# A change to a kernel

A Trainium2 kernel in raw Bass. Each change is traced through the code before it is run; then its result is given, and at the end why.

## The inputs

The reference program's inputs, by name, type and shape:

~~~text
x: float32 [64, 64, 128]
ctx_1024: float32 [64, 64, 128]
g_xattn: float32 [2]
g_ffn: float32 [2]
L0_xattn_Wq: float32 [128, 128]
L0_xattn_Wk: float32 [128, 128]
L0_xattn_Wv: float32 [128, 128]
L0_xattn_Wo: float32 [128, 128]
L0_ffn_ln1_w: float32 [2, 128]
L0_ffn_ln1_b: float32 [2, 128]
L0_ffn_ln2_w: float32 [2, 128]
L0_ffn_ln2_b: float32 [2, 128]
L0_ffn_wq: float32 [2, 128, 128]
L0_ffn_wk: float32 [2, 128, 128]
L0_ffn_wv: float32 [2, 128, 128]
L0_ffn_wo: float32 [2, 128, 128]
L0_ffn_bq: float32 [2, 128]
L0_ffn_bk: float32 [2, 128]
L0_ffn_bv: float32 [2, 128]
L0_ffn_bo: float32 [2, 128]
L0_ffn_gate_w: float32 [2, 128, 8]
L0_ffn_gate_b: float32 [2, 8]
L0_ffn_e_w1: float32 [2, 8, 128, 512]
L0_ffn_e_b1: float32 [2, 8, 512]
L0_ffn_e_w2: float32 [2, 8, 512, 128]
L0_ffn_e_b2: float32 [2, 8, 128]
L1_xattn_Wi_w: float32 [8, 384]
L1_xattn_Wi_b: float32 [8]
L1_xattn_Wf_w: float32 [8, 384]
L1_xattn_Wf_b: float32 [8]
L1_xattn_gn_w: float32 [128]
L1_xattn_gn_b: float32 [128]
L1_ffn_weight_int8: int8 [128, 128]
L1_ffn_weight_scale: float32 [128, 1]
L1_ffn_bias: float32 [128]
~~~

## The kernel

This version passes the check below. Parts that the changes do not touch are left out, as marked.

~~~python
from contextlib import ExitStack
import concourse.bass as bass
from concourse import mybir
P = 128
NSEQ, SEQ, D = 64, 64, 128
TOK = NSEQ * SEQ
NT = TOK // P
SPT = P // SEQ
HEADS, HD = 16, 8
MH, MHD = 8, 16
NE, DFF = 8, 512
CH = DFF // P
BLK = 512
NB = TOK // BLK
SUB = BLK // P
# ... lines 16 to 27 left out
ITEMS = 2 * NSEQ
QUAD = 4
QN = QUAD * SEQ
NQUAD = (ITEMS + (QUAD - 1) * NE) // QUAD
PLACES = QUAD * NQUAD
EPS = 1e-5
# ... lines 34 to 43 left out
AXX = mybir.AxisListType.X
def seen(eng, sem, value):
    if isinstance(value, int) and value <= 0:
        return
    eng.wait_ge(sem, value)
def capped(value, most):
    return min(value, most) if isinstance(value, int) else value
def arrived(t, par, each):
    return (t - par) * (each // 2) + each
def pipeline(eng, steps, n=NT, unroll=4):
    last = max(step[0] for step in steps)
    head = (last + unroll) // unroll * unroll
    def call(step, t, k):
        step[1](t, k % 2, *(k % buffers for buffers in step[2:]))
    for i in range(head):
        for step in steps:
            if i >= step[0]:
                call(step, i - step[0], i - step[0])
    with eng.Fori(head // unroll, n // unroll, 1) as turn:
        i0 = turn * unroll
        for u in range(unroll):
            for step in steps:
                call(step, i0 + (u - step[0]), u - step[0])
    for i in range(n // unroll * unroll, n + last):
        for step in steps:
            if 0 <= i - step[0] < n:
                call(step, i - step[0], i - step[0])
def build(nc, A, out):
    with ExitStack() as ctx:
        def sb(name, shape, dt=F32):
            return ctx.enter_context(nc.sbuf_tensor(name, shape, dt))
# ... lines 75 to 78 left out
        def tile(buf, t):
            return buf[:, bass.ds(t * P, P)]
        x_res = sb("x_res", [P, NT * D])
        inner_all = sb("inner_all", [P, TOK + QN])
        h_all = sb("h_all", [P, TOK + QN])
        inner, h_t = inner_all[:, 0:TOK], h_all[:, 0:TOK]
# ... lines 85 to 98 stand in the diff
        rows = sb("rows", [1, 1024])
        rowb = sb("rowb", [P, 5 * D + 20])
# ... lines 101 to 103 left out
        ident = sb("ident", [P, P])
        identb = sb("identb", [P, P], BF16)
        ones_row = sb("ones_row", [1, P])
# ... lines 107 to 109 left out
        kmask4 = sb("kmask4", [P, 4, SEQ])
# ... lines 111 to 120 left out
        before = sb("before", [NSEQ, NSEQ])
# ... lines 122 to 128 left out
        mean = sb("mean", [P, NT])
# ... lines 130 to 133 left out
        rstd = sb("rstd", [P, NT])
        xn = sb("xn", [P, 2, D])
        xcts = sb("xcts", [P, 2, 2, P])
# ... lines 137 to 143 stand in the diff
        km = kbd[:, :, :, :].rearrange("p b a n -> p b (a n)").rearrange("p b (s h k) -> p b s h k", s=SPT, h=8)
        vst = sb("vst", [P, VBUFS, SPT, HEADS // 2, 2, HD + 1])
        obias = sb("obias", [P, LAYERS, D])
        vbd16 = sb("vbd16", [P, 2, SPT, MH, MHD + 1])
        rowmax = sb("rowmax", [P, 2, HEADS])
        work = sb("work", [P, 2 * CH * BLK])
        wraw = work[:, 2048:2560].rearrange("p (k d) -> p k d", k=4)
        hx = work[:, 0:2 * BLK].rearrange("p (b n) -> p b n", b=2)
        onehot_b = work[:, :].rearrange("p (b j n) -> p b j n", b=4, n=P)
# ... lines 153 to 158 stand in the diff
        shifted = work[:, 0:2048].rearrange("p (b n) -> p b n", b=2)
        probs = work[:, 2048:4096].rearrange("p (b n) -> p b n", b=2)
# ... lines 161 to 163 left out
        probs_t = sb("probs_t", [P, 2, 1024])
        gels = probs_t[:, :, :]
# ... lines 166 to 171 stand in the diff
        first = sb("first", [P, NT])
        best1 = sb("best1", [P, NT])
# ... lines 174 to 206 left out
        row_from = sb("row_from", [P, NTURN], U32)
        xg = sb("xg", [P, XBUFS, D])
# ... lines 209 to 214 stand in the diff
        avec = cw
        maxes = cand
# ... lines 217 to 227 left out
        ps_t = psum("ps_t", 1024)
        ps_o = psum("ps_o", 512)
        ps_x = psum("ps_x", 512)
        ps_a = psum("ps_a", 512)
        ps_v = psum("ps_v", 512)
        x_d = nc.dram_tensor("x_rows", (TOK, D), F32, kind="Internal").ap()
        y_d = nc.dram_tensor("y_rows", (YROWS, D), F32, kind="Internal").ap()
        ps_s3 = ps_s[:, :].rearrange("p (r n) -> p r n", r=2)
        names = """x_loaded weights_loaded b2b_loaded ffn_w_loaded pool_const setup_t setup_copied dve_setup
        bn_done stat_link vare_ready std_ready rstd_ready xn_ready xt_ready xts_ready ctx_used
        scores_begun proj_ready k_ready qk_ready kbd_ready vbd_ready scores_ready max_ready shifted_ready probs_ready
        pt_ready pts_ready yt_ready yts_ready o_ready recip_ready y_ready outp_ready x_updated bias_added
# ... lines 240 to 247 stand in the diff
        S = {n: sem(n) for n in names.split()}
        ctx_loaded = [S["ctx0_loaded"], S["ctx1_loaded"]]
        dup_loaded = [S["dup0_loaded"], S["dup1_loaded"]]
        out_stored = [S["out0_stored"], S["out1_stored"]]
        xg_loaded = [S["xg0_loaded"], S["xg1_loaded"], S["xg2_loaded"], S["xg3_loaded"]]
        y_stored = [S["y0_stored"], S["y1_stored"], S["y2_stored"], S["y3_stored"]]
# ... lines 254 to 261 stand in the diff
        out_v = out.rearrange("(u v s) i d -> u (s i) v d", v=QT, s=SPT)
        CONSTS = []
        block = ctx.enter_context(nc.Block())
        ROUTE_EXP = 12
        ROUTE_COUNTS = ROUTE_EXP + 3
# ... lines 267 to 273 stand in the diff
        def vec(kind, l):
            c = 2 * kind + l
# ... lines 276 to 279 left out
        R_GNW, R_GNB, R_WS, R_B1, R_GB1, R_G, R_GB0 = 0, D, 2 * D, 3 * D, 4 * D, 4 * D + 8, 4 * D + 12
        R_BO, R_GI = 4 * D + 20, 6 * D + 20
# ... lines 282 to 285 left out
        for name, at in row_loads:
# ... lines 287 to 290 left out
            flat = ap.rearrange("a b -> (b a)") if len(ap.shape) == 2 else ap
# ... lines 292 to 311 left out
        def _(sp):
# ... lines 313 to 315 left out
            def ctx_load(base):
                def fn(t, par):
                    seen(sp, S["ctx_used"], base + t - 1)
                    sp.dma_start(ctx_in[:, par, :], ctx_v[bass.ds(t, 1), :, :].rearrange("a p d -> p (a d)")
                                 ).then_inc(ctx_loaded[par], 16)
                return fn
# ... lines 322 to 334 left out
            sp.wait_ge(S["xn_ready"], PRE0 + NT)
            sp.dma_start(x_d.rearrange("(t p) d -> p t d", p=P), h_t.rearrange("p (t d) -> p t d", d=D)
                         ).then_inc(S["xa_stored"], 16)
            def turn_store(t, par, slot_):
                sp.wait_ge(S["turn_y"], t + 1)
                sp.dma_start(y_d[bass.ds(t * TURN, TURN), :], ty[:, slot_, :]).then_inc(y_stored[slot_], 16)
# ... lines 341 to 347 stand in the diff
                sp.dma_start(out_v[bass.ds(t, 1), :, :, :].rearrange("a p v d -> p (a v) d"),
                             o3[:, par, :].rearrange("p (v d) -> p v d", v=QT)
                             ).then_inc(out_stored[par], 16)
            pipeline(sp, [(0, store)], NT // QT)
            for par in range(2):
                sp.wait_ge(out_stored[par], 16 * (NT // QT // 2))
        @block.gpsimd
        def _(pool):
            n = [0]
            def fresh(ins):
                n[0] += 1
                ins.then_inc(S["pool_const"], 1)
                pool.wait_ge(S["pool_const"], n[0])
# ... lines 361 to 379 left out
            def other_constants():
# ... lines 381 to 388 left out
                head_mask(kmask4, 4, MHD, SEQ, 4 * MHD)
                fresh(pool.memset(vmask16[:, :, :], 0.0))
# ... lines 391 to 397 stand in the diff
                        v = vbd16[half * 64:(half + 1) * 64, par, :, :, MHD:MHD + 1].rearrange(
                            "p s (n g) o -> p s n g o", g=2)[:, :, :, 1 - half, :]
# ... lines 400 to 484 left out
            def quad_rows(t, par):
                seen(pool, S["quad_hid"], t - 1)
                for g in range(QUAD):
                    q = pool.value_load(col_of[0:1, bass.ds(QUAD * t + g, 1)], min_val=0, max_val=TOK + QN - SEQ)
                    i = pool.tensor_copy(hs[:, par, g * SEQ:(g + 1) * SEQ], h_all[:, bass.ds(q, SEQ)])
# ... lines 490 to 511 stand in the diff
                pool.tensor_tensor(vbd16[:, par, :, :, 0:MHD].rearrange("p s h d -> p (s h) d"),
                                   ctx_dup[:, par, :, :].rearrange("p s (h d) -> p (s h) d", d=MHD),
                                   vmask16[:, :, :], ALU.mult).then_inc(S["vb16_ready"], 1)
            def adiag_step(t, par):
                seen(pool, S["a_ready"], t - 1)
# ... lines 517 to 534 stand in the diff
                pool.tensor_tensor(o3[:, par, :], o1[:, par, :], x_res[:, bass.ds(t * QW, QW)], ALU.add
                                   ).then_inc(S["o3_ready"], 1)
            pipeline(pool, [(0, finish)], NT // QT)
        @block.scalar
        def _(act):
            for dst, src in small_loads[N_WLOADS // 2:]:
                act.dma_start(dst, src).then_inc(S["weights_loaded"], 16)
            act.dma_start(b2b[:, :, :], A["L0_ffn_e_b2"][0:1, :, :].to_broadcast([P, NE, D])).then_inc(S["b2b_loaded"], 16)
            k = [0]
            def copied(dst, src):
                k[0] += 1
                act.wait_ge(S["setup_t"], k[0])
                nc.scalar.copy(dst, src).then_inc(S["setup_copied"], 1)
            copied(wx[:, :, :].rearrange("p a d -> p (a d)"), ps_s[:, 0:4 * D])
            copied(rowb[:, 512:532], ps_v[:, 0:20])
            act.wait_ge(S["setup_copied"], 2)
# ... lines 551 to 566 stand in the diff
                        i = nc.scalar.activation(xts[:, par, :], ps_x[:, 0:P], ACT.Identity,
                                                 bias=vec(vk + 1, l), scale=vec(vk, l))
                    i.then_inc(S["xts_ready"], 1)
                return fn
            def evac_qkv(base, l):
                def fn(t, par, slot):
                    act.wait_ge(S["proj_ready"], ATT[base] + t + 1)
                    seen(act, S["scores_ready"], ATT[base] + t - 1)
                    dst = kts[:, par, :, :].rearrange("p s k -> p (s k)")
                    if l is None:
                        nc.scalar.copy(dst, ps_a[:, P:2 * P]).then_inc(S["k_ready"], 1)
# ... lines 578 to 580 left out
                    if l is None:
                        nc.scalar.copy(qts[:, par, :], ps_a[:, 0:P]).then_inc(S["qk_ready"], 1)
# ... lines 583 to 585 left out
                    for g in range(2):
                        h_ = slice(64 * g, 64 * g + 64)
# ... lines 588 to 611 left out
            def pre_affine(g):
                act.wait_ge(S["pre_tr"], g + 1)
                seen(act, S["logits_ps"], g - 1)
                nc.scalar.activation(hx[:, g % 2, :], (ps_x, ps_a)[g % 2][:, :], ACT.Identity, bias=vec(3, 0),
                                     scale=vec(2, 0)).then_inc(S["pre_sb"], 1)
# ... lines 617 to 620 left out
            def turn_affine(t, par):
                act.wait_ge(S["turn_tr"], t + 1)
                nc.scalar.activation(txs[:, par, :], (ps_x, ps_a)[par][:, 0:TURN], ACT.Identity, bias=vec(3, 0),
                                     scale=vec(2, 0)).then_inc(S["turn_x"], 1)
# ... lines 625 to 668 left out
            act.wait_ge(S["ffn_w_loaded"], 16 * 4)
# ... lines 670 to 713 stand in the diff
            def unshift(t, par):
# ... lines 715 to 718 left out
            def evac_q8(t, par):
                act.wait_ge(S["q8t_ps"], t + 1)
                seen(act, S["acc8_ready"], t - 1)
                nc.scalar.copy(q8t[:, par, :], q8ps[par]).then_inc(S["q8t_ready"], 1)
            pipeline(act, [(3, evac_q8), (1, unshift)], NT // QT)
        @block.tensor
        def _(pe):
            pe.wait_ge(S["pool_const"], CONSTS[0])
            pe.wait_ge(S["weights_loaded"], 16 * N_WLOADS)
            def mm(o, a, b, start=True, stop=True):
                return nc.tensor.matmul(o, a, b, start=start, stop=stop, skip_group_check=True)
            for k in range(4):
                i = nc.tensor.transpose(ps_s[:, k * D:(k + 1) * D], wraw[:, k, :], ident[:, :])
            i.then_inc(S["setup_t"], 1)
            mm(ps_v[:, 0:20], ones_row[:, :], rows[:, 512:532]).then_inc(S["setup_t"], 1)
# ... lines 734 to 742 stand in the diff
                pe.wait_ge(S["setup_copied"], 4)
# ... lines 744 to 746 left out
                i.then_inc(S["setup_t"], 1)
# ... lines 748 to 754 stand in the diff
                def fn(t, par):
                    pe.wait_ge(S["xn_ready"], nbase + t + 1)
                    nc.tensor.transpose(ps_x[:, 0:P], xn[:, par, :], ident[:, :]).then_inc(S["xt_ready"], 1)
                return fn
            def project(base, l):
                w = (lambda k: wx[:, k, :]) if l is None else (lambda k: wself[:, l, k, :])
                def fn(t, par):
                    pe.wait_ge(S["xts_ready"], TB[base] + t + 1)
# ... lines 763 to 766 left out
                    for s in range(SPT):
                        for g in range(2):
                            at = 2 * P + s * SEQ
# ... lines 770 to 773 left out
            def scores(base, masked):
                def fn(t, par):
                    pe.wait_ge(S["kbd_ready"], ATT[base] + t + 1)
                    seen(pe, S["shifted_ready"], ATT[base] + t)
                    pe.sem_inc(S["scores_begun"], 1)
                    for s in range(SPT if masked else 0):
                        for r in range(2):
                            h_ = slice(64 * r, 64 * r + 64)
                            mm(ps_s3[64 * s:64 * s + 64, r, :], identb[h_, h_],
                               causal[h_, :, :].rearrange("p a b -> p (a b)"), True, False)
                    for s in range(SPT):
                        for r in range(2):
                            h_ = slice(64 * r, 64 * r + 64)
# ... lines 787 to 910 left out
            def quad_second(t, par):
# ... lines 912 to 917 left out
                i.then_inc(S["quad_out"], 1)
            pe.wait_ge(S["tables_ready"], 1)
            pipeline(pe, [(3, quad_second), (1, quad_hidden)], NQUAD, 2)
            pe.wait_ge(S["quad_added"], NQUAD)
            for b in range(NB):
                seen(pe, S["rows_added"], b - 1)
                for k in range(SUB):
# ... lines 925 to 937 stand in the diff
            pe.wait_ge(S["avec_ready"], 1)
            def decay_step(t, par):
                pe.wait_ge(S["adiag_ready"], t + 1)
# ... lines 941 to 943 left out
                mm(a, block_ones[:, :], adiag[:, par, :, :].rearrange("p a b -> p (a b)"), False, True
                   ).then_inc(S["a_ready"], 1)
            def scores16(t, par):
# ... lines 947 to 955 stand in the diff
                seen(pe, S["pts_ready"], ATT["m"] + t - 1)
# ... lines 957 to 959 left out
                i.then_inc(S["pt_ready"], 1)
# ... lines 961 to 972 stand in the diff
            nc.tensor.transpose(ps_a[0:1, 0:P], amax[:, :], ident[:, :]).then_inc(S["amrow_ps"], 1)
            pe.wait_ge(S["scale_ready"], 1)
            mm(ps_v[:, 0:1], ones_row[:, :], am1[:, 0:1]).then_inc(S["scale_ps"], 1)
# ... lines 976 to 990 left out
        def _(dve):
# ... lines 992 to 1000 left out
            def row_stats(k):
                n = [STAT_LINKS * k]
                def link(i):
                    n[0] += 1
                    i.then_inc(S["stat_link"], 1)
                    dve.wait_ge(S["stat_link"], n[0])
# ... lines 1007 to 1014 left out
                V.tensor_scalar(vare[:, :], var[:, :], EPS, None, ALU.add).then_inc(S["vare_ready"], 1)
                assert n[0] == STAT_LINKS * (k + 1)
                dve.wait_ge(S["std_ready"], k + 1)
                V.reciprocal(rstd[:, :], std[:, :]).then_inc(S["rstd_ready"], 1)
# ... lines 1019 to 1025 stand in the diff
                return fn
            def shift_step(base):
                def fn(t, par):
                    dve.wait_ge(S["scores_ready"], ATT[base] + t + 1)
                    s3 = ps_s[:, :].rearrange("p (h k) -> p h k", k=SEQ)
                    V.tensor_reduce(rowmax[:, par, :], s3, AXX, ALU.max).then_inc(S["max_ready"], 1)
                    dve.wait_ge(S["max_ready"], ATT[base] + t + 1)
                    V.tensor_tensor(shifted[:, par, :].rearrange("p (h k) -> p h k", k=SEQ), s3,
                                    rowmax[:, par, :].unsqueeze(2).to_broadcast([P, HEADS, SEQ]), ALU.subtract
                                    ).then_inc(S["shifted_ready"], 1)
                return fn
            def y_step(base):
                def fn(t, par):
                    dve.wait_ge(S["o_ready"], ATT[base] + t + 1)
                    o3_ = ps_o[:, 0:HEADS * (HD + 1)].rearrange("p (h d) -> p h d", h=HEADS)
                    V.reciprocal(recip[:, par, :].unsqueeze(2), o3_[:, :, HD:HD + 1]).then_inc(S["recip_ready"], 1)
                    dve.wait_ge(S["recip_ready"], ATT[base] + t + 1)
# ... lines 1043 to 1069 left out
            def best_two(rows_, n, l):
                k = [ROUTE_AT(l, 0)]
                def link(i):
                    k[0] += 1
                    i.then_inc(S["route_link"], 1)
                    dve.wait_ge(S["route_link"], k[0])
                r = slice(0, rows_)
                lg, c1, c2 = logits[r, 0:n, :], cw[r, 0:n, :], oneh[r, 0:n, :]
                def wide(v):
                    return v[r, 0:n].unsqueeze(2).to_broadcast([rows_, n, NE])
# ... lines 1080 to 1127 left out
                def link(i):
                    k[0] += 1
                    i.then_inc(S["slot_link"], 1)
                    dve.wait_ge(S["slot_link"], k[0])
# ... lines 1132 to 1245 left out
                def link(i):
                    k[0] += 1
                    i.then_inc(S["place_link"], 1)
                    dve.wait_ge(S["place_link"], k[0])
# ... lines 1250 to 1282 left out
            def add_quad(t, par):
                q = [dve.value_load(col_of[0:1, bass.ds(QUAD * t + g, 1)], min_val=0, max_val=TOK + QN - SEQ)
                     for g in range(QUAD)]
                dve.wait_ge(S["quad_out"], t + 1)
# ... lines 1287 to 1293 left out
            dve.wait_ge(S["quad_added"], NQUAD)
            for b in range(NB):
                dve.wait_ge(S["rows_ps"], b + 1)
                c = slice(b * BLK, (b + 1) * BLK)
                V.scalar_tensor_tensor(x_res[:, c], ps_s3[:, b % 2, :], tg[:, 2:3], x_res[:, c], ALU.mult, ALU.add
# ... lines 1299 to 1310 stand in the diff
            V.scalar_tensor_tensor(lsig[:, :, :], gf, 0.0, gtmp[:, :, :], ALU.min, ALU.subtract
                                   ).then_inc(S["gate_link"], 1)
            dve.wait_ge(S["csum_ps"], 1)
            V.tensor_copy(csum[:, :, :].rearrange("p t h -> p (t h)"), ps_v[:, 0:NT * MH]).then_inc(S["gate_link"], 1)
            dve.wait_ge(S["gate_link"], 3)
            V.tensor_tensor(avec[:, :, :], gi, csum[:, :, :], ALU.subtract).then_inc(S["avec_ready"], 1)
# ... lines 1317 to 1329 stand in the diff
                seen(dve, S["pt_ready"], ATT["m"] + t - 1)
# ... lines 1331 to 1337 stand in the diff
                    k[0] += 1
                    i.then_inc(S["gn_link"], 1)
# ... lines 1340 to 1376 stand in the diff
            V.tensor_reduce(xscale[:, 1:2], inner[:, :], AXX, ALU.max).then_inc(S["fin_link"], 1)
            dve.wait_ge(S["fin_link"], 2)
# ... lines 1379 to 1381 left out
            V.tensor_reduce(am1[:, 1:2], amrow[:, :], AXX, ALU.max).then_inc(S["fin_link"], 1)
            dve.wait_ge(S["fin_link"], 3)
            V.tensor_scalar(am1[:, 0:1], am1[:, 1:2], 1.0 / 127.0, EPS, ALU.mult, ALU.max).then_inc(S["scale_ready"], 1)
            dve.wait_ge(S["scale_ps"], 1)
            V.tensor_copy(xscale[:, 0:1], ps_v[:, 0:1]).then_inc(S["fin_link"], 1)
            dve.wait_ge(S["fin_link"], 4)
            V.reciprocal(xscale[:, 1:2], xscale[:, 0:1]).then_inc(S["fin_link"], 1)
# ... lines 1389 to 1426 left out
~~~

## The check

Each version is built for the chip and then run in the instruction-level simulator with its race detector on. The run must end, and the outputs must be finite and agree with the reference within bounds. A version can fail by a data race, a semaphore race, a deadlock, NaN or inf, wrong values, a read of memory that it has not written, or a refusal by the build. The simulator fills memory that was never written with NaN and refuses most reads of bytes that still belong to an earlier tile.

## Change 1, to the kernel above

~~~diff
--- before.py
+++ after.py
@@ -85,14 +85,13 @@
         w12 = sb("w12", [P, 2 * NE * DFF])
         w1 = w12[:, 0:NE * DFF].rearrange("p (e n) -> p e n", e=NE)
         w2 = w12[:, NE * DFF:2 * NE * DFF].rearrange("p (e c d) -> p e c d", e=NE, c=CH)
-        o_all = w12[:, 0:NT * MH * (MHD + 1)].rearrange("p (t h d) -> p t h d", t=NT, h=MH)
         wx = sb("wx", [P, 4, D])
         wself = sb("wself", [P, LAYERS, 4, D])
         gatew = sb("gatew", [P, LAYERS, NE])
         vecs = sb("vecs", [78, D])
         vec_t = sb("vec_t", [P, 78])
         wg_raw = sb("wg_raw", [2 * MH, 3, D])
-        wg_t = sb("wg_t", [P, 3, 2 * MH])
+        wg_t = sb("wg_t", [P, 2, 2 * MH])
         w8 = sb("w8", [P, D // 4], I32)
         w8f = sb("w8f", [P, D])
         w8t = sb("w8t", [P, D], BF16)
@@ -137,7 +136,6 @@
         xts, cts = xcts[:, :, 0, :], xcts[:, :, 1, :]
         ctx_in = sb("ctx_in", [P, 2, D])
         ctx_dup = sb("ctx_dup", [P, 2, SPT, D])
-        qbd = sb("qbd", [P, 2, 2, P])
         qts = sb("qts", [P, 2, P])
         kts = sb("kts", [P, 2, SPT, SEQ])
         kbd = sb("kbd", [P, 2, 8, P])
@@ -153,6 +151,8 @@
         tw1s = work[:, 0:2 * DFF].rearrange("p (b n) -> p b n", b=2)
         tw2s = work[:, 2 * DFF:6 * DFF].rearrange("p (b n) -> p b n", b=4)
         xw = work[:, 0:2 * BLK].rearrange("p (b n) -> p b n", b=2)
+        ctx4 = work[:, 2 * BLK:4 * BLK].rearrange("p (b a d) -> p b a d", b=2, a=SUB)
+        km16 = kbd[:, :, 0:4, :].rearrange("p b a n -> p b (a n)").rearrange("p b (s h k) -> p b s h k", s=SPT, h=4)
         txs = work[:, 6 * DFF:6 * DFF + 2 * TURN].rearrange("p (b n) -> p b n", b=2)
         ty = work[:, 7 * DFF:7 * DFF + XBUFS * D].rearrange("p (b n) -> p b n", b=XBUFS)
         y_first, y_second = h_all[:, 0:TOK], w12[:, 0:TOK]
@@ -166,6 +166,7 @@
         onehot_a = probs_t[:, :, 0:COLS * NTURN].rearrange("p b (j n) -> p b j n", n=NTURN)
         recip = sb("recip", [P, 2, HEADS])
         y = sb("y", [P, 2, D])
+        squares = y
         yts = sb("yts", [P, 2, P])
         logits = sb("logits", [P, NT, NE])
         cand = sb("cand", [P, NT, NE])
@@ -209,6 +210,8 @@
         tb1s = sb("tb1s", [P, XBUFS, CH])
         tb2s = sb("tb2s", [P, XBUFS, D])
         gates = sb("gates", [P, NT, 2 * MH])
+        norm_col = sb("norm_col", [P, NT, MH])
+        head_sum = sb("head_sum", [P, 2, MH])
         gtmp = oneh
         lsig = logits
         csum = sb("csum", [P, NT, MH])
@@ -240,8 +243,8 @@
         pre_tr pre_sb logits_ps logits_sb route_link route_exp mask_ready rank_ps slot_link onehots_ready inv_used rows_known xa_stored turn_tr turn_x turn_w1 turn_w2 turn_hid turn_gelu turn_out turn_y first_added xg0_loaded xg1_loaded xg2_loaded xg3_loaded y0_stored y1_stored y2_stored y3_stored in0_loaded in1_loaded in2_loaded in3_loaded hmean_ready seqlog_ready
         place_ps place_link tables_ready w1s_ready w2s_ready hs_ready quad_hid quad_gelu quad_out quad_added
         rows_ps rows_added
-        gates_ps gates_sb xct_stored gate_link gexp_ready gln_ready
-        csum_ps avec_ready adiag_ready a_ready d_ready ctil_ready qcopy_ready o_stored negmd_ready emd_ready
+        xg_tr cg_tr xg_sb cg_sb gates_ps gates_sb gate_link gexp_ready gln_ready
+        csum_ps avec_ready adiag_ready a_ready d_ready ctil_ready qcopy_ready col_ready sum_ready cent_ready sqsum_ready gained negmd_ready emd_ready
         vb16_ready gn_link square_ready gve_ready gstd_ready fin_link qb_ready amax_ready amrow_ps
         amrow_done scale_ps scale_ready q8_ready q8t_ps q8t_ready acc8_ready o1_ready o3_ready xb_ready
         ctx0_loaded ctx1_loaded dup0_loaded dup1_loaded out0_stored out1_stored """
@@ -254,8 +257,10 @@
         in_loaded = [S["in0_loaded"], S["in1_loaded"], S["in2_loaded"], S["in3_loaded"]]
         CROSS, NORM0, SELF0, PRE0, SELF1, PRE1, MLSTM, NORM1 = (k * NT for k in range(8))
         ATT = {"x": 0, 0: NT, 1: 2 * NT, "m": 3 * NT}
-        TB = {"x": 0, 0: NT, 1: 2 * NT, "m": 3 * NT}
+        TB = {"x": 0, 0: NT, 1: 2 * NT}
         UPD = {"x": 0, 0: NT, 1: 4 * NT, "m": 5 * NT}
+        NCHUNK = 4
+        CHUNK = NT // NCHUNK
         x_v = A["x"].rearrange("(t s) i d -> (s i) t d", s=SPT)
         ctx_v = A["ctx_1024"].rearrange("(t s) i d -> t (s i) d", s=SPT)
         ctxd_v = A["ctx_1024"].rearrange("(t s) i d -> t i s d", s=SPT)
@@ -267,7 +272,6 @@
         ROUTE_LINKS = (ROUTE_EXP + 3, ROUTE_COUNTS + 6)
         STAT_LINKS = 6
         PLACE_TABLES = 14
-        GN_CENTRED = 7
         def ROUTE_AT(l, k):
             return sum(ROUTE_LINKS[:l]) + k
         q8ps = [bank[:, :].bitcast(BF16)[:, 0:QW] for bank in (ps_x, ps_a)]
@@ -341,7 +345,13 @@
             pipeline(sp, [(0, turn_store, XBUFS)], NTURN)
             sp.wait_ge(S["x_updated"], UPD[0] + NT + 2 * NT)
             expert_load(1)
-            pipeline(sp, [(0, ctx_load(NT))])
+            def group_load(g):
+                seen(sp, S["cg_tr"], g - 1)
+                sp.dma_start(ctx4[:, g % 2, :, :], ctx_v[g * SUB:(g + 1) * SUB, :, :].rearrange("a p d -> p a d")
+                             ).then_inc(ctx_loaded[g % 2], 16)
+            sp.wait_ge(S["quad_out"], NQUAD)
+            for g in range(NB):
+                group_load(g)
             pipeline(sp, [(0, dup_load)])
             def store(t, par):
                 sp.wait_ge(S["o3_ready"], t + 1)
@@ -391,7 +401,6 @@
                 v = vmask16[:, :, :].rearrange("p (n g) d -> p n g d", g=2)
                 for half in range(2):
                     fresh(pool.memset(v[half * 64:(half + 1) * 64, :, half, :], 1.0))
-                fresh(pool.memset(qbd[:, :, :, :], 0.0))
                 fresh(pool.memset(vbd16[:, :, :, :, :], 1.0))
                 for half in range(2):
                     for par in range(2):
@@ -490,22 +499,9 @@
                 i.then_inc(S["hs_ready"], 1)
             pool.wait_ge(S["pre_sb"], 2 * NB)
             pipeline(pool, [(0, quad_rows), (1, second_weights)], NQUAD, 2)
-            def store_xct(t, par):
-                pool.wait_ge(S["xts_ready"], TB["m"] + t + 1)
-                for g in range(SPT):
-                    for r in range(2):
-                        to, at = slice(64 * g, 64 * g + 64), slice(64 * r, 64 * r + 64)
-                        pool.tensor_copy(h_t[to, bass.ds(t * P + r * SEQ, SEQ)], xts[at, par, g * SEQ:(g + 1) * SEQ])
-                        i = pool.tensor_copy(inner[to, bass.ds(t * P + r * SEQ, SEQ)],
-                                             cts[at, par, g * SEQ:(g + 1) * SEQ])
-                i.then_inc(S["xct_stored"], 1)
-            def kbd16_step(t, par):
+            def query_copy(t, par):
                 seen(pool, S["scores_ready"], ATT["m"] + t - 1)
-                for r in range(2):
-                    i = pool.tensor_tensor(kbd[:, par, 2 * r:2 * r + 2, :].rearrange("p a (b k) -> p (a b) k", k=SEQ),
-                                           inner[:, bass.ds(t * P + r * SEQ, SEQ)].unsqueeze(1).to_broadcast([P, 4, SEQ]),
-                                           kmask4[:, :, :], ALU.mult)
-                i.then_inc(S["kbd_ready"], 1)
+                pool.tensor_copy(qts[:, par, :], h_t[:, bass.ds(t * P, P)]).then_inc(S["qcopy_ready"], 1)
             def vbd16_step(t, par):
                 pool.wait_ge(dup_loaded[par], arrived(t, par, 32))
                 seen(pool, S["o_ready"], ATT["m"] + t - 1)
@@ -517,18 +513,19 @@
                 pool.tensor_tensor(adiag[:, par, :, :],
                                    avec[:, bass.ds(t, 1), :].rearrange("p a h -> p (a h)").unsqueeze(2).to_broadcast([P, MH, SEQ]),
                                    delta[:, :, :], ALU.mult).then_inc(S["adiag_ready"], 1)
-            pipeline(pool, [(2, store_xct)])
-            pool.wait_ge(S["xct_stored"], NT)
+            def gain(t, par):
+                pool.wait_ge(S["square_ready"], t + 1)
+                pool.tensor_tensor(tile(h_t, t), tile(h_t, t), rowb[:, R_GNW:R_GNW + D], ALU.mult
+                                   ).then_inc(S["gained"], 1)
+            pool.wait_ge(S["xg_sb"], NB)
             pool.wait_ge(S["avec_ready"], 1)
-            pipeline(pool, [(6, vbd16_step), (2, kbd16_step), (0, adiag_step)])
+            pipeline(pool, [(6, vbd16_step), (2, query_copy), (0, adiag_step), (10, gain)])
             x3 = x_res[:, :].rearrange("p (t d) -> p t d", d=D)
-            pool.wait_ge(S["xn_ready"], MLSTM + NT)
-            pool.tensor_tensor(x3, x3, rowb[:, R_GNB:R_GNB + D].unsqueeze(1).to_broadcast([P, NT, D]), ALU.add
-                               ).then_inc(S["xb_ready"], 1)
             pool.wait_ge(S["xn_ready"], NORM1 + NT)
+            pool.wait_ge(S["xb_ready"], NB)
             pool.tensor_tensor(x3, x3, rowb[:, R_B1:R_B1 + D].unsqueeze(1).to_broadcast([P, NT, D]), ALU.add
                                ).then_inc(S["xb_ready"], 1)
-            pool.wait_ge(S["xb_ready"], 2)
+            pool.wait_ge(S["xb_ready"], NB + 1)
             def finish(t, par):
                 pool.wait_ge(S["o1_ready"], t + 1)
                 seen(pool, out_stored[par], arrived(t, par, 16) - 16)
@@ -551,16 +548,13 @@
             nc.scalar.activation(tg[:, :], rowb[:, R_G:R_G + 4], ACT.Tanh).then_inc(S["setup_copied"], 1)
             def late_setup():
                 copied(vec_t[:, :], ps_t[:, 0:78])
-                copied(wg_t[:, :, :].rearrange("p a d -> p (a d)"), ps_o[:, 0:48])
+                copied(wg_t[:, :, :].rearrange("p a d -> p (a d)"), ps_o[:, 0:32])
                 copied(rowb[:, 0:512], ps_a[:, 0:512])
                 copied(w8t[:, :], ps_x[:, 0:P])
                 copied(obias[:, :, :].rearrange("p l d -> p (l d)"), ps_t[:, 0:2 * D])
             def evac_t(base, l, vk, both):
                 def fn(t, par):
                     act.wait_ge(S["xt_ready"], TB[base] + t + 1)
-                    if base == "m":
-                        seen(act, S["gates_ps"], t - 1)
-                        seen(act, S["xct_stored"], t - 1)
                     if vk is None:
                         i = nc.scalar.copy(xcts[:, par, :, :].rearrange("p a k -> p (a k)"), ps_x[:, 0:2 * P])
                     else:
@@ -670,44 +664,43 @@
             act.wait_ge(S["tables_ready"], 1)
             pipeline(act, [(2, quad_gelu), (0, first_weights)], NQUAD, 2)
             row_std(6)
-            pipeline(act, [(1, evac_t("m", None, None, True))])
+            for g in range(NB):
+                act.wait_ge(S["cg_tr"], g + 1)
+                nc.scalar.copy(inner[:, g * BLK:(g + 1) * BLK], (ps_o, ps_v)[g % 2][:, :]).then_inc(S["cg_sb"], 1)
+                act.wait_ge(S["xg_tr"], g + 1)
+                nc.scalar.copy(h_t[:, g * BLK:(g + 1) * BLK], (ps_x, ps_a)[g % 2][:, :]).then_inc(S["xg_sb"], 1)
             act.wait_ge(S["gate_link"], 1)
             nc.scalar.activation(gtmp[:, :, :], gtmp[:, :, :], ACT.Exp).then_inc(S["gexp_ready"], 1)
             act.wait_ge(S["gexp_ready"], 1)
             nc.scalar.activation(gtmp[:, :, :], gtmp[:, :, :], ACT.Ln, bias=1.0).then_inc(S["gln_ready"], 1)
-            def query_copy(t, par):
-                if isinstance(t, int) and t == 0:
-                    act.wait_ge(S["xct_stored"], NT)
+            def keys(t, par):
                 seen(act, S["scores_ready"], ATT["m"] + t - 1)
-                for g in range(SPT):
-                    rows_ = slice(64 * g, 64 * g + 64)
-                    i = nc.scalar.copy(qbd[rows_, par, :, SEQ * g:SEQ * g + SEQ],
-                                       h_t[rows_, bass.ds(t * P, P)].rearrange("p (r k) -> p r k", r=2))
-                i.then_inc(S["qcopy_ready"], 1)
+                for h in range(4):
+                    i = nc.scalar.activation(km16[:, par, :, h, :], inner[:, bass.ds(t * P, P)].rearrange("p (s k) -> p s k", s=SPT),
+                                             ACT.Copy, scale=kmask4[:, h, 0:1])
+                i.then_inc(S["kbd_ready"], 1)
             def decay_exp(t, par):
                 act.wait_ge(S["shifted_ready"], ATT["m"] + t + 1)
                 seen(act, S["ctil_ready"], t - 1)
                 nc.scalar.activation(probs[:, par, 0:512], shifted[:, par, 0:512], ACT.Exp).then_inc(S["d_ready"], 1)
             def evac_ctil(t, par):
                 act.wait_ge(S["pt_ready"], ATT["m"] + t + 1)
-                seen(act, S["o_ready"], ATT["m"] + t - 1)
                 nc.scalar.copy(probs_t[:, par, 0:512], (ps_a, ps_x)[par][:, :]).then_inc(S["pts_ready"], 1)
-            def store_o(t, par):
+            def copy_col(t, par):
                 act.wait_ge(S["o_ready"], ATT["m"] + t + 1)
-                bank = (ps_o, ps_v)[par]
-                for s_ in range(SPT):
-                    r_ = slice(64 * s_, 64 * s_ + 64)
-                    at = s_ * MH * (MHD + 1)
-                    i = nc.scalar.copy(w12[r_, bass.ds(t * (MH * (MHD + 1)), MH * (MHD + 1))],
-                                       bank[r_, at:at + MH * (MHD + 1)])
-                i.then_inc(S["o_stored"], 1)
-            pipeline(act, [(8, store_o), (6, evac_ctil), (3, decay_exp), (2, query_copy)])
+                o = (ps_o, ps_v)[par][:, 0:MH * (MHD + 1)].rearrange("p (h d) -> p h d", h=MH)
+                nc.scalar.copy(norm_col[:, bass.ds(t, 1), :].rearrange("p a h -> p (a h)").unsqueeze(2), o[:, :, MHD:MHD + 1]
+                               ).then_inc(S["col_ready"], 1)
+            def square(t, par):
+                act.wait_ge(S["cent_ready"], t + 1)
+                seen(act, S["sqsum_ready"], t - 1)
+                nc.scalar.activation(squares[:, par, :], tile(h_t, t), ACT.Square).then_inc(S["square_ready"], 1)
+            act.wait_ge(S["cg_sb"], NB)
+            pipeline(act, [(8, copy_col), (9, square), (6, evac_ctil), (3, decay_exp), (2, keys)])
             act.wait_ge(S["negmd_ready"], 1)
             nc.scalar.activation(csum[:, :, :], csum[:, :, :], ACT.Exp, scale=-1.0).then_inc(S["emd_ready"], 1)
-            act.wait_ge(S["gn_link"], GN_CENTRED)
-            nc.scalar.activation(inner[:, :], h_t[:, :], ACT.Square).then_inc(S["square_ready"], 1)
             act.wait_ge(S["gve_ready"], 1)
-            nc.scalar.activation(gtmp[:, :, :], lsig[:, :, :], ACT.Sqrt).then_inc(S["gstd_ready"], 1)
+            nc.scalar.activation(gtmp[:, :, :], lsig[:, :, :], ACT.Sqrt, scale=1.0 / MHD).then_inc(S["gstd_ready"], 1)
             row_std(7)
             act.wait_ge(S["amrow_ps"], 1)
             nc.scalar.copy(amrow[:, :], ps_a[0:1, 0:P]).then_inc(S["amrow_done"], 1)
@@ -734,9 +727,9 @@
             pe.wait_ge(S["setup_copied"], 2)
             def late_setup():
                 nc.tensor.transpose(ps_t[:, 0:78], vecs[:, :], ident[0:78, 0:78]).then_inc(S["setup_t"], 1)
-                for k in range(3):
-                    i = nc.tensor.transpose(ps_o[:, k * 16:(k + 1) * 16], wg_raw[:, k, :], ident[0:16, 0:16])
-                i.then_inc(S["setup_t"], 1)
+                mm(ps_o[:, 0:16], wg_raw[:, 0, :], ident[0:16, 0:16])
+                mm(ps_o[:, 16:32], wg_raw[:, 1, :], ident[0:16, 0:16], True, False)
+                mm(ps_o[:, 16:32], wg_raw[:, 2, :], ident[0:16, 0:16], False, True).then_inc(S["setup_t"], 1)
                 mm(ps_a[:, 0:512], ones_row[:, :], rows[:, 0:512]).then_inc(S["setup_t"], 1)
                 pe.wait_ge(S["dve_setup"], 1)
                 nc.tensor.transpose(ps_x[:, 0:P], w8f[:, :], ident[:, :]).then_inc(S["setup_t"], 1)
@@ -748,7 +741,7 @@
                 pe.wait_ge(S["setup_copied"], 8)
             def ctx_transpose(base):
                 def fn(t, par):
-                    pe.wait_ge(ctx_loaded[par], (8 * NT if base == "m" else 0) + arrived(t, par, 16))
+                    pe.wait_ge(ctx_loaded[par], arrived(t, par, 16))
                     nc.tensor.transpose(ps_x[:, P:2 * P], ctx_in[:, par, :], ident[:, :]).then_inc(S["ctx_used"], 1)
                 return fn
             def transposes(base, nbase):
@@ -925,13 +918,35 @@
                     c = (b * SUB + k) * P
                     i = nc.tensor.transpose(ps_s3[:, b % 2, k * P:(k + 1) * P], inner[:, c:c + P], ident[:, :])
                 i.then_inc(S["rows_ps"], 1)
-            def gates_step(t, par):
-                pe.wait_ge(S["xts_ready"], TB["m"] + t + 1)
-                seen(pe, S["gates_sb"], t)
-                for k, a in enumerate((xts, cts, cts)):
-                    mm(ps_a[:, 0:16], a[:, par, :], wg_t[:, k, :], k == 0, False)
-                mm(ps_a[:, 0:16], ones_row[:, :], rows[:, R_GI:R_GI + 16], False, True).then_inc(S["gates_ps"], 1)
-            pipeline(pe, [(2, gates_step), (1, ctx_transpose("m")), (1, transposes("m", MLSTM))])
+            def context_group(g):
+                pe.wait_ge(ctx_loaded[g % 2], 8 * NT + 16 * (g // 2 + 1))
+                seen(pe, S["cg_sb"], g - 1)
+                for q in range(SUB):
+                    i = nc.tensor.transpose((ps_o, ps_v)[g % 2][:, q * P:(q + 1) * P], ctx4[:, g % 2, q, :], ident[:, :])
+                i.then_inc(S["cg_tr"], 1)
+            def x_group(g):
+                pe.wait_ge(S["xn_ready"], MLSTM + (g + 1) * SUB)
+                seen(pe, S["xg_sb"], g - 1)
+                for q in range(SUB):
+                    i = nc.tensor.transpose((ps_x, ps_a)[g % 2][:, q * P:(q + 1) * P], xw[:, g % 2, q * P:(q + 1) * P],
+                                            ident[:, :])
+                i.then_inc(S["xg_tr"], 1)
+            def gates_group(g):
+                pe.wait_ge(S["cg_sb"], g + 1)
+                pe.wait_ge(S["xg_sb"], g + 1)
+                for t in range(g * SUB, (g + 1) * SUB):
+                    mm(ps_t[:, t * 16:(t + 1) * 16], tile(inner, t), wg_t[:, 1, :], False, False)
+                    i = mm(ps_t[:, t * 16:(t + 1) * 16], tile(h_t, t), wg_t[:, 0, :], False, True)
+                return i
+            mm(ps_t[:, 0:NT * 16].rearrange("p (t n) -> p t n", n=16), ones_row[:, :],
+               rows[:, R_GI:R_GI + 16].unsqueeze(1).to_broadcast([1, NT, 16]), True, False)
+            for g in range(NB + 1):
+                if g < NB:
+                    context_group(g)
+                    x_group(g)
+                if g:
+                    i = gates_group(g - 1)
+            i.then_inc(S["gates_ps"], 1)
             pe.wait_ge(S["gate_link"], 2)
             mm(ps_v[:, 0:NT * MH], block_tri[:, :], lsig[:, :, :].rearrange("p t h -> p (t h)")
                ).then_inc(S["csum_ps"], 1)
@@ -947,9 +962,12 @@
                 pe.wait_ge(S["qcopy_ready"], t + 1)
                 pe.wait_ge(S["kbd_ready"], ATT["m"] + t + 1)
                 seen(pe, S["ctil_ready"], t)
-                for r_ in range(2):
-                    i = mm(ps_s3[:, r_, 0:4 * SEQ], qbd[:, par, r_, :],
-                           kbd[:, par, 2 * r_:2 * r_ + 2, :].rearrange("p a k -> p (a k)"))
+                pe.sem_inc(S["scores_begun"], 1)
+                for s in range(SPT):
+                    for r in range(2):
+                        h_ = slice(64 * r, 64 * r + 64)
+                        i = mm(ps_s3[64 * s:64 * s + 64, r, 0:4 * SEQ], qts[h_, par, s * SEQ:(s + 1) * SEQ],
+                               km16[h_, par, s, :, :].rearrange("p h k -> p (h k)"))
                 i.then_inc(S["scores_ready"], 1)
             def transpose_ctil(t, par):
                 pe.wait_ge(S["ctil_ready"], t + 1)
@@ -961,12 +979,13 @@
             def weigh16(t, par):
                 pe.wait_ge(S["pts_ready"], ATT["m"] + t + 1)
                 pe.wait_ge(S["vb16_ready"], t + 1)
-                seen(pe, S["o_stored"], t - 1)
-                o = (ps_o, ps_v)[par][:, 0:SPT * MH * (MHD + 1)].rearrange("p (s n) -> p s n", s=SPT)
+                seen(pe, S["cent_ready"], t - 1)
                 for j in range(MH // 2):
                     a = 2 * j * (MHD + 1)
-                    i = mm(o[:, :, a:a + 2 * (MHD + 1)], probs_t[:, par, j * P:(j + 1) * P],
-                           vbd16[:, par, :, 2 * j:2 * j + 2, :].rearrange("p s h d -> p s (h d)"))
+                    for s in range(SPT):
+                        i = mm((ps_o, ps_v)[par][64 * s:64 * s + 64, a:a + 2 * (MHD + 1)],
+                               probs_t[:, par, j * P + s * SEQ:j * P + (s + 1) * SEQ],
+                               vbd16[:, par, s, 2 * j:2 * j + 2, :].rearrange("p h d -> p (h d)"))
                 i.then_inc(S["o_ready"], 1)
             pipeline(pe, [(7, weigh16), (5, transpose_ctil), (1, decay_step), (3, scores16)])
             pe.wait_ge(S["amax_ready"], 1)
@@ -1019,7 +1038,7 @@
                 dve.wait_ge(S["rstd_ready"], k + 1)
             def norm_step(src, base, tb):
                 def fn(t, par):
-                    if tb == "m" or isinstance(t, int):
+                    if isinstance(t, int):
                         seen(dve, S["xt_ready"], TB[tb] + t - 1)
                     V.tensor_scalar(xn[:, par, :], tile(src, t), mean[:, bass.ds(t, 1)], rstd[:, bass.ds(t, 1)],
                                     ALU.subtract, ALU.mult).then_inc(S["xn_ready"], 1)
@@ -1299,12 +1318,27 @@
                                        ).then_inc(S["rows_added"], 1)
             dve.wait_ge(S["rows_added"], NB)
             pipeline(dve, [(0, sums_step(x_res))], unroll=8)
-            def gates_copy(t, par):
-                dve.wait_ge(S["gates_ps"], t + 1)
-                V.tensor_copy(gates[:, bass.ds(t, 1), :], ps_a[:, 0:16].unsqueeze(1)).then_inc(S["gates_sb"], 1)
+            def m_norm(g):
+                if g >= 2:
+                    dve.wait_ge(S["xg_tr"], g - 1)
+                for q in range(SUB):
+                    t = g * SUB + q
+                    V.tensor_scalar(xw[:, g % 2, q * P:(q + 1) * P], tile(x_res, t), mean[:, t:t + 1], rstd[:, t:t + 1],
+                                    ALU.subtract, ALU.mult).then_inc(S["xn_ready"], 1)
+            def m_bias(g):
+                dve.wait_ge(S["xn_ready"], MLSTM + (g + 1) * SUB)
+                xg3 = x_res[:, g * BLK:(g + 1) * BLK].rearrange("p (t d) -> p t d", d=D)
+                V.tensor_tensor(xg3, xg3, rowb[:, R_GNB:R_GNB + D].unsqueeze(1).to_broadcast([P, SUB, D]), ALU.add
+                                ).then_inc(S["xb_ready"], 1)
             row_stats(MLSTM // NT)
-            pipeline(dve, [(0, norm_step(x_res, MLSTM, "m")), (2, gates_copy)])
-            dve.wait_ge(S["gates_sb"], NT)
+            for g in range(NB + 1):
+                if g < NB:
+                    m_norm(g)
+                if g:
+                    m_bias(g - 1)
+            dve.wait_ge(S["gates_ps"], 1)
+            V.tensor_copy(gates[:, :, :].rearrange("p t n -> p (t n)"), ps_t[:, 0:NT * 16]).then_inc(S["gates_sb"], 1)
+            dve.wait_ge(S["gates_sb"], 1)
             gi, gf = gates[:, :, 0:MH], gates[:, :, MH:2 * MH]
             V.scalar_tensor_tensor(gtmp[:, :, :], gf, -1.0, gf, ALU.mult, ALU.min).then_inc(S["gate_link"], 1)
             dve.wait_ge(S["gln_ready"], 1)
@@ -1317,13 +1351,13 @@
             def decay_shift(t, par):
                 dve.wait_ge(S["a_ready"], t + 1)
                 a3 = ps_t[:, par * 512:(par + 1) * 512].rearrange("p (h k) -> p h k", k=SEQ)
-                V.tensor_reduce(rowmax[:, par, 0:MH], a3, AXX, ALU.max).then_inc(S["max_ready"], 1)
+                V.tensor_reduce(maxes[:, bass.ds(t, 1), :].rearrange("p a h -> p (a h)"), a3, AXX, ALU.max
+                                ).then_inc(S["max_ready"], 1)
                 dve.wait_ge(S["max_ready"], ATT["m"] + t + 1)
                 seen(dve, S["d_ready"], t - 1)
-                V.tensor_copy(maxes[:, bass.ds(t, 1), :], rowmax[:, par:par + 1, 0:MH])
                 V.tensor_tensor(shifted[:, par, 0:512].rearrange("p (h k) -> p h k", k=SEQ), a3,
-                                rowmax[:, par, 0:MH].unsqueeze(2).to_broadcast([P, MH, SEQ]), ALU.subtract
-                                ).then_inc(S["shifted_ready"], 1)
+                                maxes[:, bass.ds(t, 1), :].rearrange("p a h -> p (a h)").unsqueeze(2).to_broadcast([P, MH, SEQ]),
+                                ALU.subtract).then_inc(S["shifted_ready"], 1)
             def ctil_step(t, par):
                 dve.wait_ge(S["d_ready"], t + 1)
                 dve.wait_ge(S["scores_ready"], ATT["m"] + t + 1)
@@ -1331,7 +1365,21 @@
                 V.tensor_tensor(ctil[:, par, :].rearrange("p (r n) -> p r n", r=2), ps_s3[:, :, 0:4 * SEQ],
                                 probs[:, par, 0:512].rearrange("p (r n) -> p r n", r=2), ALU.mult
                                 ).then_inc(S["ctil_ready"], 1)
-            pipeline(dve, [(4, ctil_step), (2, decay_shift)])
+            def centre(t, par):
+                dve.wait_ge(S["o_ready"], ATT["m"] + t + 1)
+                o = (ps_o, ps_v)[par][:, 0:MH * (MHD + 1)].rearrange("p (h d) -> p h d", h=MH)
+                V.tensor_reduce(head_sum[:, par, :], o[:, :, 0:MHD], AXX, ALU.add).then_inc(S["sum_ready"], 1)
+                dve.wait_ge(S["sum_ready"], t + 1)
+                dve.wait_ge(S["col_ready"], t + 1)
+                V.scalar_tensor_tensor(tile(h_t, t).rearrange("p (h d) -> p h d", h=MH),
+                                       head_sum[:, par, :].unsqueeze(2).to_broadcast([P, MH, MHD]), -1.0 / MHD,
+                                       o[:, :, 0:MHD], ALU.mult, ALU.add).then_inc(S["cent_ready"], 1)
+            def square_sum(t, par):
+                dve.wait_ge(S["square_ready"], t + 1)
+                V.tensor_reduce(lsig[:, bass.ds(t, 1), :].rearrange("p a h -> p (a h)"),
+                                squares[:, par, :].rearrange("p (h d) -> p h d", h=MH), AXX, ALU.add
+                                ).then_inc(S["sqsum_ready"], 1)
+            pipeline(dve, [(4, ctil_step), (2, decay_shift), (8, centre), (10, square_sum)])
             def head_norms():
                 k = [0]
                 def link(i):
@@ -1340,37 +1388,32 @@
                     dve.wait_ge(S["gn_link"], k[0])
                 def flat(a):
                     return a[:, :, :].rearrange("p t h -> p (t h)")
-                def wide(a):
-                    return flat(a).unsqueeze(2).to_broadcast([P, NT * MH, MHD])
-                y3 = h_t[:, :].rearrange("p (n d) -> p n d", d=MHD)
                 dve.wait_ge(S["shifted_ready"], ATT["m"] + NT)
                 V.tensor_tensor(csum[:, :, :], csum[:, :, :], maxes[:, :, :], ALU.add).then_inc(S["negmd_ready"], 1)
-                dve.wait_ge(S["o_stored"], NT)
-                o3d = w12[:, 0:NT * MH * (MHD + 1)].rearrange("p (n d) -> p n d", d=MHD + 1)
-                link(V.tensor_scalar(flat(avec).unsqueeze(2), o3d[:, :, MHD:MHD + 1], 0.25, None, ALU.mult))
-                link(V.scalar_tensor_tensor(flat(avec), flat(avec), -1.0, flat(avec), ALU.mult, ALU.max))
+                dve.wait_ge(S["col_ready"], NT)
+                col = flat(norm_col)
+                link(V.tensor_scalar(col, col, 0.25, None, ALU.mult))
+                link(V.scalar_tensor_tensor(col, col, -1.0, col, ALU.mult, ALU.max))
                 dve.wait_ge(S["emd_ready"], 1)
-                link(V.tensor_tensor(flat(avec), flat(avec), flat(csum), ALU.max))
-                link(V.tensor_scalar(flat(avec), flat(avec), 1e-6, 4.0, ALU.add, ALU.mult))
-                link(V.reciprocal(flat(maxes), flat(avec)))
-                link(V.tensor_tensor(y3, o3d[:, :, 0:MHD], wide(maxes), ALU.mult))
-                V.tensor_reduce(flat(lsig), y3, AXX, ALU.add).then_inc(S["gate_link"], 1)
-                dve.wait_ge(S["gate_link"], 4)
-                link(V.scalar_tensor_tensor(y3, wide(lsig), -1.0 / MHD, y3, ALU.mult, ALU.add))
-                assert k[0] == GN_CENTRED
-                dve.wait_ge(S["square_ready"], 1)
-                link(V.tensor_reduce(flat(lsig), inner[:, :].rearrange("p (n d) -> p n d", d=MHD), AXX, ALU.add))
-                V.tensor_scalar(flat(lsig), flat(lsig), 1.0 / MHD, EPS, ALU.mult, ALU.add).then_inc(S["gve_ready"], 1)
+                link(V.tensor_tensor(col, col, flat(csum), ALU.max))
+                link(V.tensor_scalar(col, col, 1e-6, 4.0, ALU.add, ALU.mult))
+                link(V.tensor_tensor(col, col, col, ALU.mult))
+                dve.wait_ge(S["sqsum_ready"], NT)
+                V.scalar_tensor_tensor(flat(lsig), col, EPS * MHD, flat(lsig), ALU.mult, ALU.add
+                                       ).then_inc(S["gve_ready"], 1)
                 dve.wait_ge(S["gstd_ready"], 1)
                 link(V.reciprocal(flat(gtmp), flat(gtmp)))
-                link(V.tensor_tensor(y3, y3, wide(gtmp), ALU.mult))
-                yt = h_t[:, :].rearrange("p (t d) -> p t d", d=D)
-                x3 = x_res[:, :].rearrange("p (t d) -> p t d", d=D)
-                link(V.tensor_tensor(yt, yt, rowb[:, R_GNW:R_GNW + D].unsqueeze(1).to_broadcast([P, NT, D]), ALU.mult))
-                dve.wait_ge(S["xb_ready"], 1)
-                V.tensor_tensor(x3, x3, yt, ALU.add).then_inc(S["x_updated"], 1)
+                dve.wait_ge(S["gained"], NT)
+                dve.wait_ge(S["xb_ready"], NB)
+                w = CHUNK * D
+                for q in range(NCHUNK):
+                    y3 = h_t[:, q * w:(q + 1) * w].rearrange("p (n d) -> p n d", d=MHD)
+                    link(V.tensor_tensor(y3, y3, gtmp[:, q * CHUNK:(q + 1) * CHUNK, :].rearrange("p t h -> p (t h)").unsqueeze(2)
+                                         .to_broadcast([P, CHUNK * MH, MHD]), ALU.mult))
+                    V.tensor_tensor(x_res[:, q * w:(q + 1) * w], x_res[:, q * w:(q + 1) * w], h_t[:, q * w:(q + 1) * w], ALU.add
+                                    ).then_inc(S["x_updated"], 1)
             head_norms()
-            dve.wait_ge(S["x_updated"], UPD["m"] + 1)
+            dve.wait_ge(S["x_updated"], UPD["m"] + NCHUNK)
             pipeline(dve, [(0, sums_step(x_res))], unroll=8)
             plain_norm(x_res, inner, NORM1, False)
             V.tensor_reduce(xscale[:, 0:1], inner[:, :], AXX, ALU.min).then_inc(S["fin_link"], 1)
~~~

### Trace

1. The hunks, in order:
   - Buffers: `o_all` and `qbd` go, `wg_t` shrinks to [P,2,16]. New views are `ctx4` (work 1024:2048), `km16` (kbd blocks 0:4) and `squares = y`. New tiles are `norm_col` and `head_sum`.
   - Semaphores: `xct_stored` and `o_stored` go. Added are `xg_tr`, `cg_tr`, `xg_sb`, `cg_sb`, `col_ready`, `sum_ready`, `cent_ready`, `sqsum_ready`, `gained`.
   - Constants: `TB["m"]` and `GN_CENTRED` go; `NCHUNK=4`, `CHUNK=8` arrive.
   - SP: eight context group loads replace 32 tile loads.
   - Pool: `query_copy` and `gain` arrive; `store_xct`, `kbd16_step` and the first bias add go.
   - ACT: group evacuations, `keys`, `copy_col`, `square`; `evac_ctil` loses an `o_ready` wait; Sqrt gains a scale.
   - PE: the gate weights of k=1,2 are summed at setup. Grouped transposes use ps_o/ps_v and ps_x/ps_a, gates go to ps_t, and scores and weigh16 work on 64-partition tiles.
   - DVE: `m_norm`, `m_bias`, one gates copy, direct `maxes`, `centre`, `square_sum`, rewritten `head_norms`.

2. Space. Removed: `qbd` 2048 B and 64 B of `wg_t`. Added: `norm_col` 1024 B and `head_sum` 64 B. The total falls.

3. Gate weights. `mm(ps_o[:, 0:16], wg_raw[:, 0, :], ident[0:16, 0:16])` gives [128,16], a transpose. Columns 16:32 start on k=1 and accumulate k=2. The second start clears bits, not the data in 0:16, as the Trainium skill's PSUM page says. The copy of 32 columns matches the 32 elements of `wg_t`, and there is still one `setup_t` increment. Since xct was `xts, cts, cts`, summing weights 1 and 2 is exact algebra.

4. Context groups, NB=8. The cross phase leaves each `ctx_loaded[par]` at 16*16 = 256 = 8*NT. Group 0 waits 272, group 2 waits 288, group 7 waits 256+64 on par 1. Group g+2 loads only after `cg_tr` >= g+1, so two DMAs never share one semaphore in flight. `ctx4` lies in work; SP first waits `quad_out` NQUAD, the last PE use of the quad weights. Whether anything in `add_quad` reads work cannot be seen, as its lines are left out.

5. Do ACT's writes of `inner` hit earlier readers? The row transposes of `inner` stand before `context_group(0)` on PE, and matmuls complete in program order, so `cg_tr` covers them. ACT also passes `row_std(6)` first, which follows the DVE sums. ps_o and ps_v are written after PE's `quad_added` wait.

6. x groups. `m_norm(g)` for g=2 waits `xg_tr` 1, group 0 transposed: the right slot. PE waits 192+4(g+1) on `xn_ready`, and `seen(pe, S["xg_sb"], g - 1)` protects the bank. The order of PE is c0 x0 c1 x1 gates0 and so on; ACT g needs only `cg_tr` g+1 and `xg_tr` g+1. At g=7 ACT produces 8, which gates_group(7) waits for. No cycle.

7. Gates in ps_t. 32*16 = 512 fp32 fill exactly one bank. The bias matmul starts and sets all bits; later `start=False` matmuls add. `R_GI` = 788, end 804, inside rows. DVE copies after the single `gates_ps`; `decay_step` overwrites only after `avec_ready`. `gate_link` runs 1, 2, 3, and the fourth increment went with its wait.

8. Bias add. `m_bias(g)` waits `xn_ready` for the group, so `m_norm` has read x_res. `xb_ready` reaches 8 from DVE. Pool adds the ninth only after NORM1, and waits 9. DVE's wait for 8 precedes it.

9. Scores. qts rows 64r hold heads 4r..4r+3. `km16` masks with `kmask4[:, h, 0:1]`, the mask the old product applied to both partition halves. The view has 512 = 2*4*64 elements. Row tile r writes only bank r, so different row tiles do not share a bank. Slot reuse: both writers wait `scores_ready` 96+t-1, so t=0 gives 95, covering tile 30 of SELF1. `kbd_ready` moves to ACT with the same count per tile. A per-partition scale is legal for ACTIVATE, and immediate bias stays with Copy. The added `scores_begun` increments feed no new printed wait.

10. weigh16. For s, tokens `j*P+s*SEQ` meet `vbd16[:, par, s]` and land at partitions 64s, columns 34j to 34j+33; four j fill 136. Each start clears bits only, and nothing accumulates. Reuse waits `cent_ready` >= t-1, tile t-2 centred, and `centre` itself waits `col_ready`, so both readers are done.

11. Removed `seen(act, S["o_ready"], ...)` in `evac_ctil`: can ACT overwrite probs_t while weigh16(t-2) reads it? In iteration i, `copy_col(i-8)` runs first and waits `o_ready` 96+i-7. `evac_ctil` has t=i-6 and needs 96+t-1 = 96+i-7. Identical, so the wait is implied. In the tail i=37, evac 31 follows copy_col 29: also covered.

12. Deadlock of the four pipelines. PE iteration i needs `keys(i-3)` and `evac(i-7)` of ACT i-1, pool i-1, and ctil(i-4) of DVE i. That ctil needs d_ready(i-4) of ACT i-1 and scores(i-4) of PE i-1. DVE centre(i-8) needs PE i-1 and copy_col(i-8), the first step of ACT i. ACT square(i-9) needs cent of DVE i-1. Pool gain(i-10) needs square of ACT i-1. Every edge goes back or to a step placed first. Heads are 12 for last=9 and 10, and 12 <= 32, with parity preserved by unroll 4.

13. h_t ownership. `centre(t)` overwrites the tile after `o_ready(t)`, which follows qcopy(t) through scores. `square` reads after `cent_ready`; `gain` and `square_sum` follow `square_ready`. `head_sum[par]` is rewritten after o_ready(t), which followed cent_ready t-1.

14. Do two engines touch one bank in `centre`? `V.tensor_reduce(head_sum...)` waits only `o_ready`, and so does ACT's `copy_col`. Both read (ps_o, ps_v)[par]; DVE waits `col_ready` only after the reduce. The Trainium skill's PSUM page says that reads against reads on one bank and quadrant also collide on the chip. As a data race it is read against read, with no write between. The PE write is ordered by step 10. Whether the check reports such a pair is not shown; this stays open as a risk.

15. Mathematics. n = 4(max(|0.25c|,e)+1e-6). The old result was (c'/n)/sqrt(sum/(16n²)+eps). The new one is c'/sqrt(sum/16+eps*n²): `col` squared times `EPS * MHD` plus sums, and Sqrt with scale 1/16. These are equal. Gain before rstd commutes, and squares are taken before gain. Chunks: w=1024, y3 [P,64,16] against gtmp 8*8=64. `x_updated` rises 4 and the wait is +4.

16. Operands: `scalar_tensor_tensor` in `centre` has one PSUM input. Pool touches only SBUF. `lsig` columns are rewritten after `csum_ps`, and `maxes` is read in head_norms after `shifted_ready`.

17. Weighing. The riskiest new access is the pair of simultaneous reads in step 14; the reuse of those banks by `weigh16` is closed by `seen(pe, S["cent_ready"], t - 1)`. The dropped wait is closed by `copy_col`'s `o_ready` wait. No certain fault was found, so a pass is forecast, with a bank conflict as the remaining possibility.

Verdict before the run: it passes the check (chance of passing: 77 in 100).

### Result

The version failed with a data race.

~~~text
PsumBankConflict: PSUM bank conflict (core 0): DVE READ(ps_o) and the earlier Activation READ(ps_o) both use PSUM bank 4, partitions 0-31, and nothing orders them: the earlier instruction is Activation instruction #1454 and engine DVE is only synchronized with Activation instructions through #1449.
Prior Instruction I-2962 : ACT TensorCopy wait:S[o_ready]>=97 out=[dt.float32@norm_col_set:[[256, 128], [1, 8]]] in=[dt.float32@ps_o_set+16:[[512, 128], [17, 8]]]  update:S[col_ready]++1
Current Instruction I-9555 : DVE TensorReduce wait:S[o_ready]>=97 out=[dt.float32@head_sum_set:[[16, 128], [1, 8]]] in=[dt.float32@ps_o_set:[[512, 128], [17, 8], [1, 16]]] op=AluOpType.add axis=AxisListType.X  update:S[sum_ready]++1
~~~

## Trying a fix

Step 14 found it: DVE's `head_sum` reduce and ACT's `copy_col` both wait only `o_ready` >= 97, for tile 0, and read `ps_o`, bank 4. The `col_ready` wait comes one instruction late; moving it above the reduce covers `ps_v` too and needs no new semaphore.

~~~diff
--- before.py
+++ after.py
@@ -1369,7 +1369,7 @@
                 dve.wait_ge(S["o_ready"], ATT["m"] + t + 1)
                 o = (ps_o, ps_v)[par][:, 0:MH * (MHD + 1)].rearrange("p (h d) -> p h d", h=MH)
+                dve.wait_ge(S["col_ready"], t + 1)
                 V.tensor_reduce(head_sum[:, par, :], o[:, :, 0:MHD], AXX, ALU.add).then_inc(S["sum_ready"], 1)
                 dve.wait_ge(S["sum_ready"], t + 1)
-                dve.wait_ge(S["col_ready"], t + 1)
                 V.scalar_tensor_tensor(tile(h_t, t).rearrange("p (h d) -> p h d", h=MH),
                                        head_sum[:, par, :].unsqueeze(2).to_broadcast([P, MH, MHD]), -1.0 / MHD,
~~~

Both DVE reads of tile t now follow ACT's read. The next ACT read of that bank follows `weigh16` of t+2, which waits `cent_ready` >= t+1. No count changes, and `centre` already needed `col_ready`, which `copy_col` supplies from `o_ready` alone, so no cycle arises. The first run stopped at tile 0, so `square`, `gain` and the rewritten `head_norms` may still hide a fault; their printed waits hold on recount, which makes a pass likely. Chance of passing: 85 in 100.

The patched version passed the check.

The run confirms that the moved `col_ready` wait clears the conflict and that nothing hidden behind it fails the check; the patched version was not run on a chip. The patch cures the fault. It gives up the overlap of the `head_sum` reduce with the same tile's `copy_col`, which was the fault itself. The `o_ready` wait left in `centre` is now implied by `col_ready` and harmless.

## Why change 1 failed

The Trainium skill's PSUM page decides the case: two engines on one bank and quadrant at the same time collide, reads against reads and disjoint columns included. Where such reads overlap on a chip, the page reports `PSUM_COLLISION`, status 1004 and mostly wrong data for the readers; this kernel was not run there. Before the change, ACT's `store_o` was the one printed reader of the output of `weigh16`, so no second reader needed ordering.

The trace in hindsight. Step 14 found the exact pair and cited the rule, then set it aside as "read against read, with no write between" and left open whether the check reports it. The cited page counts reads against reads, so the step should have closed as a fault. Step 17 then weighed the ordering of writes against a read pair; `seen(pe, S["cent_ready"], t - 1)` orders PE's next write, not the two reads of one tile against each other.

Step 10's "both readers are done" is true for bank reuse but says nothing of the readers against each other. In step 12, "Every edge goes back or to a step placed first" holds, and the patched version bears it out: moving the `col_ready` wait earlier adds no cycle, since `copy_col` is ACT's first step.

To carry over. When a change lets a second engine access a PSUM bank and quadrant that another engine uses, check that the later access waits until the earlier one has completed, even for two reads of disjoint columns with no write between.
